# Three-stage pipelined network: token blocks, bidirectional selective scan, expert and attention tail

A Trainium2 kernel in raw Bass, and a series of changes to it. Each change is traced through the code, then its result is given.

Each call of `body` overlaps up to three stages on different groups of four sequences: `token` embeds and runs two blocks of attention and feed-forward (the first one's attention is the column `c0` from the setup), `main` runs a two-direction selective scan, and `tail` runs experts, attention and a last feed-forward stage. Every engine except sync expresses its share as generators that yield step numbers, and `drive` merges main steps with side steps in the same slot order on all four of them. `main` works in `bank[0]` to `bank[4]`, while `token` and `tail` share `A`, `B`, `C` (banks 5 to 7) and the `side` buffer. Order between engines comes from named semaphores that `tick` or a DMA's `then_inc` increments and `wait_ge` reads, counted from zero in each body. Within one engine the tail's generator is exhausted before the token's begins.

## The inputs

The reference program's inputs, by name, type and shape:

~~~text
x: int32 [64, 128]
L0_tok_emb: float32 [8000, 128]
L0_tok_pos: float32 [1, 1024, 128]
L0_tok_ln1_s: float32 [2, 128]
L0_tok_ln1_b: float32 [2, 128]
L0_tok_Wqk: float32 [2, 128, 128]
L0_tok_Wv: float32 [2, 128, 128]
L0_tok_Wo: float32 [2, 128, 128]
L0_tok_rots: float32 [2, 8, 4, 16, 32]
L0_tok_ln2_s: float32 [2, 128]
L0_tok_ln2_b: float32 [2, 128]
L0_tok_W1: float32 [2, 128, 512]
L0_tok_b1: float32 [2, 512]
L0_tok_W2: float32 [2, 512, 128]
L0_tok_b2: float32 [2, 128]
L0_attn_f_in_proj: float32 [512, 128]
L0_attn_f_conv_w: float32 [256, 1, 2]
L0_attn_f_conv_b: float32 [256]
L0_attn_f_x_proj: float32 [40, 256]
L0_attn_f_dt_w: float32 [256, 8]
L0_attn_f_dt_b: float32 [256]
L0_attn_f_A_log: float32 [256, 16]
L0_attn_f_Dskip: float32 [256]
L0_attn_f_out_proj: float32 [128, 256]
L0_attn_b_in_proj: float32 [512, 128]
L0_attn_b_conv_w: float32 [256, 1, 2]
L0_attn_b_conv_b: float32 [256]
L0_attn_b_x_proj: float32 [40, 256]
L0_attn_b_dt_w: float32 [256, 8]
L0_attn_b_dt_b: float32 [256]
L0_attn_b_A_log: float32 [256, 16]
L0_attn_b_Dskip: float32 [256]
L0_attn_b_out_proj: float32 [128, 256]
L0_attn_ffn_w1: float32 [512, 128]
L0_attn_ffn_b1: float32 [512]
L0_attn_ffn_w2: float32 [128, 512]
L0_attn_ffn_b2: float32 [128]
L0_attn_ln1_g: float32 [128]
L0_attn_ln1_b: float32 [128]
L0_attn_ln2_g: float32 [128]
L0_attn_ln2_b: float32 [128]
L0_ffn_router_w: float32 [128, 8]
L0_ffn_router_b: float32 [8]
L0_ffn_w1: float32 [8, 128, 512]
L0_ffn_b1: float32 [8, 512]
L0_ffn_w2: float32 [8, 512, 128]
L0_ffn_b2: float32 [8, 128]
L1_attn_W_Q: float32 [8, 64, 128]
L1_attn_W_K: float32 [8, 64, 128]
L1_attn_W_V: float32 [8, 64, 128]
L1_attn_W_O: float32 [128, 512]
L1_ffn_and_w1: float32 [160, 160]
L1_ffn_and_b1: float32 [160]
L1_ffn_and_w2: float32 [160, 160]
L1_ffn_and_b2: float32 [160]
L1_ffn_or_w1: float32 [160, 160]
L1_ffn_or_b1: float32 [160]
L1_ffn_or_w2: float32 [160, 160]
L1_ffn_or_b2: float32 [160]
L1_ffn_xor_w1: float32 [160, 160]
L1_ffn_xor_b1: float32 [160]
L1_ffn_xor_w2: float32 [160, 160]
L1_ffn_xor_b2: float32 [160]
~~~

## The kernel

This version passes the check below. Parts that the changes do not touch are left out, as marked.

~~~python
from contextlib import ExitStack
import numpy as np
import concourse.bass as bass
from concourse import mybir
F32 = mybir.dt.float32
BF16 = mybir.dt.bfloat16
I32 = mybir.dt.int32
ALU = mybir.AluOpType
ACT = mybir.ActivationFunctionType
AX_X = mybir.AxisListType.X
NSEQ, L, D = 64, 128, 128
SEQS = 4
T = SEQS * L
NG = NSEQ // SEQS
V = 8000
TH, TDH = 8, 16
DI, DS, DTR = 256, 16, 8
HALVES = DI // 128
NE = 8
FF = 512
NF = FF // 128
AH, ADH = 8, 64
NIB = ((16, 0, 0), (48, 1, 0), (32, 0, 1), (64, 1, 1))
GE, RESULT = 160, 64
OUT_LO, OUT_HI = 80, 96
TINY = 1e-18
ROUND = 12582912.0
END = 1 << 20
BODY_MAIN = 97
SIDE_BEGIN, SIDE_END = 0, 500
BLOB = (
    [("ident", 128), ("mean", 128), ("headsum", 128), ("pos", L),
     ("wqk0", 128), ("wqk1", 128), ("wv0", 128), ("wv1", 128), ("wo0", 128), ("wo1", 128)]
    + [(f"tw1_{l}", FF) for l in range(2)] + [(f"tw2_{l}", FF) for l in range(2)]
    + [(f"{d}in", 2 * DI) for d in "fb"] + [(f"{d}xbc", HALVES * 96) for d in "fb"]
    + [(f"{d}xdt", HALVES * DTR) for d in "fb"] + [(f"{d}dtw", DI) for d in "fb"]
    + [(f"{d}out", HALVES * 128) for d in "fb"] + [(f"{d}alog", HALVES * DS) for d in "fb"]
    + [("mw1", FF), ("mw2", FF)]
    + [("router", NE), ("routerb", NE), ("before", NE * NE), ("ew1", NE * FF), ("ew2", NE * FF)]
    + [("aq", AH * ADH), ("ak", AH * ADH), ("av", AH * ADH), ("ao", 4 * 128), ("keep", 128), ("push", 128)]
    + [("nibval", 64), ("opsel", 64), ("lw1", 3 * 128 + 96), ("lw2", 6 * 128), ("lw2t", 6 * 128)]
)
COLS = (
    ["eps", "one", "tiny", "small", "mask16", "neg16", "c0"]
    + [f"t{n}{l}" for n in ("l1s", "l1b", "l2s", "l2b", "b2") for l in range(2)]
    + [f"tb1_{l}{c}" for l in range(2) for c in range(NF)]
# ... lines 47 to 55 left out
NBLOB = n
COL = {name: i for i, name in enumerate(COLS)}
BITS = [("bcast", 2 * DS * 128), ("fieldcum", 128), ("opcode", 128), ("anyop", 128), ("mark", 128)]
# ... lines 59 to 62 left out
NBITS = n
def build(nc, ids_d, emb_d, blob_d, cols_d, bits_d, out_d, groups=NG):
    ctx = ExitStack()
    def sb(name, shape, dt=F32):
        return ctx.enter_context(nc.sbuf_tensor(name, shape, dt))
    W = sb("weights", [128, NBLOB])
    COLT = sb("columns", [128, len(COLS)])
    SEL = sb("selections", [128, NBITS], BF16)
    NEGA = sb("neg_a", [128, 2 * HALVES * DS])
    def w(name, rows=128, a=0, n=None, p0=0):
        at, width = AT[name]
        return W[p0:p0 + rows, at + a:at + a + (width if n is None else n)]
    def col(name, rows=128):
        return COLT[0:rows, COL[name]:COL[name] + 1]
    def sel(name, rows=128, a=0, n=128):
        return SEL[0:rows, BAT[name][0] + a:BAT[name][0] + a + n]
# ... lines 79 to 102 left out
    bank = [ctx.enter_context(nc.psum_tensor(f"bank{i}", [128, T], F32)) for i in range(8)]
    A, B, C = bank[5], bank[6], bank[7]
    class Semaphores(dict):
        def __missing__(self, name):
            self[name] = ctx.enter_context(nc.semaphore(name))
            return self[name]
    s = Semaphores()
    count = {}
    def tick(ins, name):
        count[name] = count.get(name, 0) + 1
        ins.then_inc(s[name], 1)
        return count[name]
    def link(eng, ins, name):
        eng.wait_ge(s[name], tick(ins, name))
    set_up = ExitStack()
    done = {x: set_up.enter_context(nc.semaphore("set_" + x)) for x in ("cols", "bits", "stage", "w", "a", "v0", "v0s", "c0", "nega", "c0s")}
    with nc.Block() as block:
# ... lines 120 to 130 left out
        def _(act):
            stage = m_s[0][:, :, :].rearrange("p a t -> p (a t)")
            for i in range(0, NBITS, 1024):
                k = min(1024, NBITS - i)
                act.wait_ge(done["stage"], 16 * (i // 1024 + 1))
                nc.scalar.activation(SEL[:, i:i + k], stage[:, 0:k], ACT.Copy).then_inc(done["bits"], 1)
            act.wait_ge(done["w"], 16)
            n = 2 * HALVES * DS
            nc.scalar.activation(NEGA[:, :], W[:, AT["falog"][0]:AT["falog"][0] + n], ACT.Exp).then_inc(done["a"], 1)
        @block.tensor
        def _(pe):
            pe.wait_ge(done["w"], 16)
            pe.wait_ge(done["cols"], 16)
            nc.tensor.matmul(A[:, 0:1], w("wv0"), col("tl1b0"), start=True, stop=True).then_inc(done["v0"], 1)
            pe.wait_ge(done["v0s"], 1)
            nc.tensor.matmul(A[:, 1:2], w("wo0"), small[:, 0:1], start=True, stop=True).then_inc(done["c0"], 1)
        @block.vector
        def _(dve):
            dve.wait_ge(done["a"], 1)
            nc.vector.tensor_scalar(NEGA[:, :], NEGA[:, :], -1.0, None, ALU.mult).then_inc(done["nega"], 1)
            dve.wait_ge(done["v0"], 1)
            nc.vector.tensor_copy(small[:, 0:1], A[:, 0:1]).then_inc(done["v0s"], 1)
            dve.wait_ge(done["c0"], 1)
            nc.vector.tensor_copy(col("c0"), A[:, 1:2]).then_inc(done["c0s"], 1)
    numbers = sorted(x.num for x in done.values())
    nc.vector.sem_clear(range(numbers[0], numbers[-1] + 1))
    nc.all_engine_barrier()
    set_up.close()
    def body(g_token, do_main, do_tail, g_out, do_token):
        count.clear()
        class Steps:
            def __init__(self, parts):
                self.gen = (t for part in parts for t in part)
                self.at = next(self.gen, END)
            def upto(self, t):
                while self.at <= t:
                    self.at = next(self.gen, END)
        def drive(main, token, tail):
            if do_main:
                m = Steps([main()])
                parts = ([tail()] if do_tail else []) + ([token()] if do_token else [])
                q = Steps(parts)
                first = TAIL0 if do_tail else TOK0
                last = TOK0 + TOKN if do_token else TAIL0 + TAILN
                for k in range(BODY_MAIN):
                    m.upto(k)
                    q.upto(first + (last - first) * (k + 1) // BODY_MAIN)
                m.upto(END - 1)
                q.upto(END - 1)
            else:
                Steps(([tail()] if do_tail else []) + ([token()] if do_token else [])).upto(END - 1)
        TQ = 3 if do_tail else 0
        TAIL0, TAILN, TOK0, TOKN = 100, 230, 400, 70
        block = nc.Block()
        with block:
            @block.tensor
            def _(pe):
                mm = nc.tensor.matmul
                def ln(p, q, t0, x, ready, bk):
                    yield t0
                    pe.wait_ge(s[ready[0]], ready[1])
                    tick(mm(bk[:, :], w("mean"), x, start=True, stop=True), p + "mean")
                    yield t0 + 3
                    pe.wait_ge(s[p + "sq"], q + 1)
                    tick(mm(bk[:, :], w("mean"), s_sq if p != "m_" else m_sq[:, :], start=True, stop=True), p + "var")
                def ffn(p, q, t0, x, w1, w2, gbuf, hb, yb, ready):
                    for c in range(NF + 1):
# ... lines 198 to 201 left out
                            if c >= 2:
                                pe.wait_ge(s[p + "g"], q * NF + c - 1)
                            tick(mm(hb[c % 2][:, :], w(w1, a=128 * c, n=128), x, start=True, stop=True), p + "h")
                        if c:
                            pe.wait_ge(s[p + "g"], q * NF + c)
                            tick(mm(yb[:, :], w(w2, a=128 * (c - 1), n=128), gbuf[:, (c - 1) % 2],
                                    start=(c == 1), stop=(c == NF)), p + "y")
                def token():
                    emb = side[:, 18]
                    y1, y2 = side[:, 4], side[:, 5]
                    gbuf = side[:, 6:8]
                    yield TOK0 + 2
                    for j in range(SEQS):
                        pe.wait_ge(s[f"t_emb{j}"], 16)
                        last = nc.tensor.transpose(A[:, j * L:(j + 1) * L], emb[:, j * D:(j + 1) * D], w("ident"))
                    tick(last, "t_embT")
                    yield from ln("l_", TQ + 0, TOK0 + 4, y1, ("t_y1", 1), A)
                    yield from ffn("t_", 0, TOK0 + 10, s_xn, "tw1_0", "tw2_0", gbuf, (A, B), C, ("l_ln", TQ + 1))
                    yield from ln("l_", TQ + 1, TOK0 + 20, y2, ("t_y2", 1), A)
                    yield TOK0 + 26
                    pe.wait_ge(s["l_ln"], TQ + 2)
                    tick(mm(A[:, :], w("wqk0"), s_xn, start=True, stop=True), "t_q")
                    tick(mm(B[:, :], w("wqk1"), s_xn, start=True, stop=True), "t_q")
                    for j in range(SEQS):
                        last = mm(C[:, j * D:(j + 1) * D], s_xn[:, j * L:(j + 1) * L], w("wv1"), start=True, stop=True)
                    tick(last, "t_v")
                    yield TOK0 + 28
                    for c, bk in enumerate((A, B)):
                        pe.wait_ge(s["t_qsq"], c + 1)
                        tick(mm(bk[:, :], w("headsum"), side[:, 8 + c], start=True, stop=True), "t_n2")
                    qa, ka, E = side[:, 14:16], side[:, 16:18], side[:, 8:10]
                    vaug = side[:, 18:20].rearrange("p a t -> p (a t)")[:, 0:SEQS * TH * 17]\
                        .rearrange("p (j h e) -> p j h e", j=SEQS, h=TH)
                    for it in range(TH + 1):
                        yield TOK0 + 32 + 2 * it
                        if it < TH:
                            c, r = it // 4, slice(32 * (it % 4), 32 * (it % 4) + 32)
                            if it == 0:
                                pe.wait_ge(s["t_ka"], 1)
                            else:
                                pe.wait_ge(s["t_e"], it)
                            for j in range(SEQS):
                                last = mm(A[:, j * L:(j + 1) * L], ka[r, c, j * L:(j + 1) * L],
                                          qa[r, c, j * L:(j + 1) * L], start=True, stop=True)
                            tick(last, "t_s")
                        if it:
                            pe.wait_ge(s["t_e"], it)
                            if it == 1:
                                pe.wait_ge(s["t_va"], 1)
                            for j in range(SEQS):
                                o = C[:, 136 * j + 17 * (it - 1):136 * j + 17 * it] if j < 3 else B[:, 17 * (it - 1):17 * it]
                                last = mm(o, E[:, (it - 1) % 2, j * L:(j + 1) * L], vaug[:, j, it - 1, :],
                                          start=True, stop=True)
                            tick(last, "t_o")
                    yield TOK0 + 51
                    pe.wait_ge(s["t_on"], 1)
                    for j in range(SEQS):
                        last = nc.tensor.transpose(A[:, j * L:(j + 1) * L], side[:, 20, j * D:(j + 1) * D], w("ident"))
                    tick(last, "t_oT")
                    yield TOK0 + 54
                    pe.wait_ge(s["t_oTs"], 1)
                    tick(mm(A[:, :], w("wo1"), side[:, 21], start=True, stop=True), "t_att")
                    yield from ln("l_", TQ + 2, TOK0 + 56, y1, ("t_y1", 2), A)
                    yield from ffn("t_", 1, TOK0 + 62, s_xn, "tw1_1", "tw2_1", gbuf, (A, B), C, ("l_ln", TQ + 3))
                def main():
                    yield from ln("m_", 0, 0, h_cur[:, :], ("m_in", 1), bank[0])
                    for d, dn in enumerate("fb"):
                        t0 = 6 + 34 * d
                        yield t0
                        if d == 0:
                            pe.wait_ge(s["m_ln"], 1)
                        else:
                            pe.wait_ge(s["m_yg"], 1)
                            pe.wait_ge(s["m_hc"], DS)
                            pe.wait_ge(s["m_bs"], DS)
                        for e in range(2 * HALVES):
                            tick(mm(bank[e][:, :], w(dn + "in", a=128 * e, n=128), m_xin[:, :], start=True, stop=True),
                                 "m_xz")
                        yield t0 + 3
                        pe.wait_ge(s["m_u"], 2 * (d + 1))
                        for h in range(HALVES):
                            mm(bank[0][0:96, :], w(dn + "xbc", a=96 * h, n=96), m_u[:, h],
                               start=(h == 0), stop=(h == HALVES - 1))
                        for h in range(HALVES):
                            last = mm(bank[1][0:DTR, :], w(dn + "xdt", a=DTR * h, n=DTR), m_u[:, h],
                                      start=(h == 0), stop=(h == HALVES - 1))
                        tick(last, "m_x")
                        yield t0 + 5
                        pe.wait_ge(s["m_dtr"], d + 1)
                        pe.wait_ge(s["m_gate"], 2 * (d + 1))
                        for h in range(HALVES):
                            tick(mm(bank[2 + h][:, :], w(dn + "dtw", rows=DTR, a=128 * h, n=128), dtr,
                                    start=True, stop=True), "m_dtp")
                        for st in range(DS + 2):
                            yield t0 + 13 + st
                            n = d * DS + st
                            if st == 0:
                                pe.wait_ge(s["m_bc"], d + 1)
                                pe.wait_ge(s["m_v"], d + 1)
                            if st < DS:
                                if st:
                                    pe.wait_ge(s["m_bs"], n)
                                tick(mm(bank[2][:, :], sel("bcast", 96, a=128 * st), bc3[:, :], start=True, stop=True),
                                     "m_b")
                                if st >= 2:
                                    pe.wait_ge(s["m_hc"], n - 1)
                                tick(mm(bank[3 + st % 2][:, :], sel("bcast", 96, a=128 * (DS + st)), bc3[:, :],
                                        start=True, stop=True), "m_c")
                            if st >= 2:
                                pe.wait_ge(s["m_hc"], n - 1)
                                for h in range(HALVES):
                                    last = mm(bank[h][:, :], w("ident"), hc[:, st % 2, h], start=(st == 2),
                                              stop=(st == DS + 1))
                                tick(last, "m_y")
                        yield t0 + 32
                        pe.wait_ge(s["m_yg"], d + 1)
                        for h in range(HALVES):
                            last = mm(bank[4][:, :], w(dn + "out", a=128 * h, n=128), m_g[:, h],
                                      start=(h == 0), stop=(h == HALVES - 1))
                        tick(last, "m_yo")
                    yield from ln("m_", 1, 74, m_xr[:, :], ("m_xr", 2), bank[0])
                    yield from ffn("mf_", 0, 80, m_x1[:, :], "mw1", "mw2", m_u, (bank[0], bank[1]), bank[2], ("m_ln", 2))
                    yield from ln("m_", 2, 90, m_xr[:, :], ("m_xr", 3), bank[0])
                def tail():
                    h2, h3 = side[:, 4], side[:, 5]
                    yield from ln("l_", 0, 100, h1c[:, :], ("e_in", 1), A)
# ... lines 328 to 359 left out
                    for i in range(8):
# ... lines 361 to 363 left out
                        if i >= 2:
                            pe.wait_ge(s["a_ke" if i % 2 else "a_qe"], i // 2)
                        tick(mm((A, B)[i % 2][:, :], w("ak" if i % 2 else "aq", a=128 * (i // 2), n=128), s_xn,
                                start=True, stop=True), "a_qk")
# ... lines 368 to 425 left out
                    for i in range(8):
# ... lines 427 to 430 left out
                        if i >= 2:
                            pe.wait_ge(s["f_rd" if i % 2 else "f_ra"], i // 2)
                        m = 128 if o < 3 else 96
                        tick(mm((B, C)[i % 2][0:m, :], w("lw1", rows=32, a=128 * o, n=m, p0=32 * r),
                                xg[32 * r:32 * r + 32], start=True, stop=True), "f_h")
                    yield 320
                    pe.wait_ge(s["f_ra"], 4)
# ... lines 438 to 441 left out
                               start=(r == 0), stop=False)
                            last = mm(bk[:, :], w("lw2t", rows=96, a=128 * (2 * o + r), n=128),
                                      side[0:96, 6 + 4 * r + 3], start=False, stop=(r == 1))
                        tick(last, "f_y")
                    yield 323
                    pe.wait_ge(s["f_out"], 1)
                    for j in range(SEQS):
                        last = nc.tensor.transpose(A[:, j * D:(j + 1) * D], side[:, 14, j * L:(j + 1) * L], w("ident"))
                    tick(last, "f_oT")
                drive(main, token, tail)
            @block.scalar
            def _(act):
                af = nc.scalar.activation
                def ln(p, q, t0, bk, xc, sq, rs):
                    yield t0 + 2
                    act.wait_ge(s[p + "xc"], q + 1)
                    tick(af(sq, xc, ACT.Square), p + "sq")
                    yield t0 + 4
                    act.wait_ge(s[p + "var"], q + 1)
                    act.preload_act_table_set("natural_log_exp_and_others")
                    link(act, af(rs, bk[:, :], ACT.Ln, bias=col("eps")), p + "lnv")
                    tick(af(rs, rs, ACT.Exp, scale=-0.5), p + "rstd")
                def ffn(p, q, t0, func, b1, gbuf, hb):
                    for c in range(NF):
                        yield t0 + 2 * c + 1
                        act.wait_ge(s[p + "h"], q * NF + c + 1)
                        if c >= 2:
                            act.wait_ge(s[p + "y"], q * NF + c - 1)
                        tick(af(gbuf[:, c % 2], hb[c % 2][:, :], func, bias=col(b1 + str(c))), p + "g")
                def token():
                    gbuf = side[:, 6:8]
                    lnb = (A, s_xc, s_sq, s_rs)
                    yield from ln("l_", TQ + 0, TOK0 + 4, *lnb)
                    yield from ffn("t_", 0, TOK0 + 10, ACT.Gelu_apprx_tanh, "tb1_0", gbuf, (A, B))
                    yield from ln("l_", TQ + 1, TOK0 + 20, *lnb)
                    yield TOK0 + 27
                    for c, bk in enumerate((A, B)):
                        act.wait_ge(s["t_q"], c + 1)
                        tick(af(side[:, 6 + c], bk[:, :], ACT.Copy), "t_qs")
                        tick(af(side[:, 8 + c], bk[:, :], ACT.Square), "t_qsq")
                    yield TOK0 + 30
                    act.wait_ge(s["t_n2c"], 2)
                    r = side[:, 12:14]
                    link(act, af(r, side[:, 10:12], ACT.Ln), "t_nrm")
                    link(act, af(r, r, ACT.Exp, scale=0.5), "t_nrm")
                    link(act, af(r, r, ACT.Ln, bias=col("small")), "t_nrm")
                    tick(af(r, r, ACT.Exp, scale=-1.0), "t_r")
                    E = side[:, 8:10]
                    for it in range(TH):
                        yield TOK0 + 33 + 2 * it
                        act.wait_ge(s["t_s"], it + 1)
                        if it >= 2:
                            act.wait_ge(s["t_o"], it - 1)
                        if it == 0:
                            act.wait_ge(s["t_ka"], 1)
                        tick(af(E[:, it % 2], A[:, :], ACT.Exp, scale=0.25), "t_e")
                    yield TOK0 + 52
                    act.wait_ge(s["t_oT"], 1)
                    tick(af(side[:, 21], A[:, :], ACT.Copy), "t_oTs")
                    yield from ln("l_", TQ + 2, TOK0 + 56, *lnb)
                    yield from ffn("t_", 1, TOK0 + 62, ACT.Gelu_apprx_tanh, "tb1_1", gbuf, (A, B))
                def main():
                    lnb = (bank[0], m_xc[:, :], m_sq[:, :], m_rs[:, :])
                    yield from ln("m_", 0, 0, *lnb)
                    for d, dn in enumerate("fb"):
                        t0 = 6 + 34 * d
                        yield t0 + 1
                        for h in range(HALVES):
                            act.wait_ge(s["m_xz"], 4 * d + 3 + h)
                            if d:
                                act.wait_ge(s["m_yo"], d)
                            tick(af(m_g[:, h], bank[2 + h][:, :], ACT.Silu), "m_gate")
                        yield t0 + 2
                        for h in range(HALVES):
                            act.wait_ge(s["m_cv"], 2 * d + h + 1)
                            tick(af(m_u[:, h], m_l[:, h], ACT.Silu), "m_u")
                        yield t0 + 4
                        act.wait_ge(s["m_x"], d + 1)
                        if d:
                            act.wait_ge(s["m_c"], DS * d)
                        tick(af(dtr, bank[1][0:DTR, :], ACT.Copy), "m_dtr")
                        tick(af(bc3[:, :], bank[0][0:96, :], ACT.Copy), "m_b1")
                        yield t0 + 6
                        act.wait_ge(s["m_r1"], d + 1)
                        tick(af(mid, m_xc[0:96, :], ACT.Copy), "m_mid")
                        yield t0 + 7
                        act.wait_ge(s["m_v"], d + 1)
                        act.preload_act_table_set("natural_log_exp_and_others")
                        link(act, af(m_e[:, :, :], m_dt[:, :, :], ACT.Abs), "m_sp")
                        link(act, af(m_e[:, :, :], m_e[:, :, :], ACT.Exp, scale=-1.0), "m_ex")
                        tick(af(m_d[:, :, :], m_e[:, :, :], ACT.Identity, scale=-0.5, bias=col("one")), "m_lo")
                        tick(af(m_l[:, :, :], m_e[:, :, :], ACT.Ln, bias=col("one")), "m_l1")
                        lo = 1 - d
                        for st in range(DS):
                            yield t0 + 13 + st
                            n = d * DS + st
                            if st == 0:
                                act.wait_ge(s["m_dtu"], d + 1)
                            act.preload_act_table_set("natural_log_exp_and_others")
                            if st >= 2:
                                act.wait_ge(s["m_scan"], n - 1)
                            for h in range(HALVES):
                                a = (2 * d + h) * DS + st
                                o = da[:, st % 2, h].rearrange("p (j t) -> p j t", j=SEQS)
                                i = m_dt[:, h].rearrange("p (j t) -> p j t", j=SEQS)
                                last = af(o[:, :, lo:lo + L - 1], i[:, :, lo:lo + L - 1], ACT.Exp,
                                          scale=NEGA[:, a:a + 1])
                            tick(last, "m_da")
                            act.wait_ge(s["m_b"], n + 1)
                            if n >= 2:
                                act.wait_ge(s["m_dbu"], n - 1)
                            tick(af(bs[:, st % 2], bank[2][:, :], ACT.Copy), "m_bs")
                    yield from ln("m_", 1, 74, *lnb)
                    yield from ffn("mf_", 0, 80, ACT.Gelu, "mb1_", m_u, (bank[0], bank[1]))
                    yield from ln("m_", 2, 90, *lnb)
                def tail():
# ... lines 558 to 561 left out
                    lg = side[:, 12, 0:SEQS * NE]
                    tick(af(lg, lg, ACT.Exp), "e_ex")
                    yield 111
                    act.wait_ge(s["e_cT"], 1)
                    tick(af(side[0:NE, 10], B[0:NE, :], ACT.Copy), "e_cTs")
                    gbuf = side[:, 6:8]
                    for n in range(NE * NF + 1):
# ... lines 569 to 575 left out
                        if n < NE * NF:
                            act.wait_ge(s["e_h"], n + 1)
                            if n >= 2:
                                act.wait_ge(s["e_y"], n - 1)
                            tick(af(gbuf[:, n % 2], A[:, :], ACT.Gelu, bias=col(f"eb1_{n // NF}{n % NF}")), "e_g")
                    yield from ln("l_", 1, 200, *lnb)
                    q, v = side[:, 6:10], side[:, 14:18]
                    for j in range(4):
                        yield 207 + 2 * j
                        act.wait_ge(s["a_qk"], 2 * j + 1)
                        tick(af(q[:, j], A[:, :], ACT.Copy), "a_qe")
                        act.wait_ge(s["a_v"], j + 1)
                        tick(af(v[:, j], C[:, :], ACT.Copy), "a_ve")
                    ms, E, ET = side[:, 18], side[:, 19], side[:, 20]
                    for i in range(2 * SEQS + 1):
                        yield 217 + 4 * i
                        if i:
                            act.wait_ge(s["a_T"], i)
                            if i >= 2:
                                act.wait_ge(s["a_z"], i - 1)
                            tick(af(ET, B[:, :], ACT.Copy), "a_et")
                        yield 218 + 4 * i
                        if i < 2 * SEQS:
                            act.preload_act_table_set("natural_log_exp_and_others")
                            act.wait_ge(s["a_nb"], i + 1)
                            if i:
                                act.wait_ge(s["a_T"], i)
                            for h in range(4):
                                last = af(E[:, h * L:(h + 1) * L], ms[:, h * L:(h + 1) * L], ACT.Exp, scale=0.125,
                                          bias=small[:, 8 + h:9 + h], accum_out=small[:, 16 + h:17 + h])
                            tick(last, "a_e")
                    yield from ln("l_", 2, 300, *lnb)
                    yield 310
                    act.wait_ge(s["f_xg"], 1)
                    tick(af(side[0:64, 18], A[0:64, :], ACT.Copy), "f_xgs")
                    for i in range(0, 8, 2):
                        yield 312 + i
                        o = i % 4
                        act.wait_ge(s["f_h"], i + 1)
                        tick(af(side[:, 6 + i], B[:, :], ACT.Relu, bias=col(f"lb1_{o}")), "f_ra")
                    yield 321
# ... lines 617 to 620 left out
                    act.wait_ge(s["f_oT"], 1)
                    tick(af(side[:, 23], A[:, :], ACT.Copy), "f_osb")
                drive(main, token, tail)
            @block.vector
            def _(dve):
                tt, ts, stt = nc.vector.tensor_tensor, nc.vector.tensor_scalar, nc.vector.scalar_tensor_tensor
                def ln(p, q, t0, bk, x, xc, rs, out, g=None, b=None):
                    yield t0 + 1
                    dve.wait_ge(s[p + "mean"], q + 1)
                    tick(tt(xc, x, bk[:, :], ALU.subtract), p + "xc")
                    yield t0 + 5
                    dve.wait_ge(s[p + "rstd"], q + 1)
                    if g is None:
                        link(dve, tt(out, xc, rs, ALU.mult), p + "ln")
                    else:
                        link(dve, tt(out, xc, rs, ALU.mult), p + "lnm")
                        link(dve, ts(out, out, col(g), col(b), ALU.mult, ALU.add), p + "ln")
                def token():
                    y1, y2 = side[:, 4], side[:, 5]
                    yield TOK0
                    dve.wait_ge(s["t_ids"], 16)
                    link(dve, ts(idxf[:, 0], idx[:, :], float(-V), float(V - 1), ALU.max, ALU.min), "t_ix")
                    link(dve, ts(idxf[:, 1], idxf[:, 0], 0.0, float(V), ALU.is_lt, ALU.mult), "t_ix")
                    link(dve, tt(idx2[:, :], idxf[:, 0], idxf[:, 1], ALU.add), "t_rows")
                    yield TOK0 + 3
                    dve.wait_ge(s["t_embT"], 1)
                    pos = w("pos").rearrange("p (a t) -> p a t", a=1).to_broadcast([128, SEQS, L])
                    link(dve, stt(y1.rearrange("p (j t) -> p j t", j=SEQS), A[:, :].rearrange("p (j t) -> p j t", j=SEQS),
                                  col("c0"), pos, ALU.add, ALU.add), "t_y1")
                    lnb = (s_xc, s_rs, s_xn)
                    yield from ln("l_", TQ + 0, TOK0 + 4, A, y1, *lnb, "tl2s0", "tl2b0")
                    yield TOK0 + 19
                    dve.wait_ge(s["t_y"], NF)
                    link(dve, ts(y2, C[:, :], col("tb20"), None, ALU.add), "t_y2")
                    yield from ln("l_", TQ + 1, TOK0 + 20, A, y2, *lnb, "tl1s1", "tl1b1")
                    yield TOK0 + 27
                    vaug = side[:, 18:20].rearrange("p a t -> p (a t)")[:, 0:SEQS * TH * 17]\
                        .rearrange("p (j h e) -> p j h e", j=SEQS, h=TH)
                    dve.wait_ge(s["t_v"], 1)
                    nc.vector.memset(vaug[:, :, :, 16:17], 1.0)
                    for j in range(SEQS):
                        last = nc.vector.tensor_copy(vaug[:, j, :, 0:16],
                                                     C[:, j * D:(j + 1) * D].rearrange("p (h e) -> p h e", h=TH))
                    tick(last, "t_va")
                    yield TOK0 + 29
                    for c, bk in enumerate((A, B)):
                        dve.wait_ge(s["t_n2"], c + 1)
                        tick(ts(side[:, 10 + c], bk[:, :], TINY, None, ALU.max), "t_n2c")
                    yield TOK0 + 31
                    dve.wait_ge(s["t_r"], 1)
                    dve.wait_ge(s["t_qs"], 2)
                    q, n2, r, tmp, qa, ka = (side[:, a:a + 2] for a in (6, 10, 12, 8, 14, 16))
                    link(dve, tt(tmp, n2, r, ALU.mult), "t_kq")
                    link(dve, tt(ka, q, r, ALU.mult), "t_kq")
                    link(dve, stt(qa, tmp, col("mask16"), q, ALU.mult, ALU.add), "t_kq")
                    link(dve, ts(ka, ka, col("neg16"), None, ALU.add), "t_ka")
                    yield TOK0 + 50
                    dve.wait_ge(s["t_o"], TH)
                    on = side[:, 20].rearrange("p (j h e) -> p j h e", j=SEQS, h=TH)
                    rc = small[:, 32:64].rearrange("p (j h e) -> p j h e", j=SEQS, e=1)
                    for j in range(SEQS):
                        o = (C[:, 136 * j:136 * j + 136] if j < 3 else B[:, 0:136]).rearrange("p (h e) -> p h e", h=TH)
                        link(dve, nc.vector.reciprocal(rc[:, j], o[:, :, 16:17]), "t_rc")
                        last = tt(on[:, j], o[:, :, 0:16], rc[:, j].to_broadcast([128, TH, 16]), ALU.mult)
                    tick(last, "t_on")
                    yield TOK0 + 55
                    dve.wait_ge(s["t_att"], 1)
                    link(dve, tt(y1, A[:, :], y1, ALU.add), "t_y1")
                    yield from ln("l_", TQ + 2, TOK0 + 56, A, y1, *lnb, "tl2s1", "tl2b1")
                    yield TOK0 + 71
                    dve.wait_ge(s["t_y"], 2 * NF)
                    link(dve, stt(y2, C[:, :], col("tb21"), y2, ALU.add, ALU.add), "t_y2")
                    link(dve, tt(y2, y1, y2, ALU.add), "t_y2")
                    tick(ts(h_next[:, :], y2, 0.5, None, ALU.mult), "t_out")
                def main():
# ... lines 696 to 762 left out
                    tick(tt(h1[:, :], m_x1[:, :], h_cur[:, :], ALU.add), "m_out")
                def tail():
                    h2, h3 = side[:, 4], side[:, 5]
                    lnb = (s_xc, s_rs, s_xn)
# ... lines 767 to 841 left out
                    yield 306
                    tick(ts(bits[:, 0:T], s_xn, 0.5, None, ALU.is_gt), "f_b")
                    link(dve, ts(bits[:, T:2 * T], s_xn, 0.5, None, ALU.is_ge), "f_b")
                    yield 308
                    first, mor, mand, active = side[:, 14], side[:, 15].bitcast(I32), side[:, 16].bitcast(I32), side[:, 17]
                    dve.wait_ge(s["f_cnt"], 3)
                    tick(stt(first, A[:, :], 0.0, bits[:, 0:T], ALU.is_equal, ALU.mult), "f_mask")
                    tick(ts(mor, B[:, :], 1.0, None, ALU.is_equal), "f_mask")
                    tick(ts(mand, B[:, :], 1.5, None, ALU.is_gt), "f_mask")
                    link(dve, ts(active, C[:, :], 4.5, None, ALU.is_gt), "f_mask")
                    for i in range(1, 8, 2):
                        yield 312 + i
                        m = 128 if i % 4 < 3 else 96
                        dve.wait_ge(s["f_h"], i + 1)
                        tick(ts(side[0:m, 6 + i], C[0:m, :], col(f"lb1_{i % 4}", m), 0.0, ALU.add, ALU.max), "f_rd")
                    yield 322
# ... lines 858 to 864 left out
                    link(dve, tt(yx, yx, active, ALU.mult), "f_s")
                    link(dve, tt(first, h3, s_xn, ALU.add), "f_s")
                    link(dve, tt(first, first, yx, ALU.add), "f_out")
                if do_main:
                    tick(nc.vector.tensor_copy(h_cur[:, :], h_next[:, :]), "m_in")
                if do_tail:
                    tick(nc.vector.tensor_copy(h1c[:, :], h1[:, :]), "e_in")
                if do_main:
                    dve.wait_ge(s["m_in"], 1)
                if do_tail:
                    dve.wait_ge(s["e_in"], 1)
                drive(main, token, tail)
            @block.gpsimd
            def _(pool):
                def token():
                    yield TOK0 + 1
                    pool.wait_ge(s["t_rows"], 1)
                    for j in range(SEQS):
                        pool.indirect_dma_start(
                            out=side[:, 18, j * D:(j + 1) * D], out_offset=None, in_=emb_d,
                            in_offset=bass.IndirectOffsetOnAxis(ap=idx2[:, j:j + 1], axis=0)).then_inc(s[f"t_emb{j}"], 16)
                    yield END - 1
                    for j in range(SEQS):
                        pool.wait_ge(s[f"t_emb{j}"], 16)
                    for j in range(SEQS):
                        pool.dma_reset(range(s[f"t_emb{j}"].num, s[f"t_emb{j}"].num + 1))
                def main():
                    for d in range(2):
                        t0 = 6 + 34 * d
                        yield t0 + 9
                        pool.wait_ge(s["m_lo"], d + 1)
                        tick(nc.gpsimd.tensor_tensor(m_d[:, :, :], m_d[:, :, :], m_e[:, :, :], ALU.mult), "m_low")
                        for st in range(DS):
                            yield t0 + 13 + st
                            n = d * DS + st
                            if st == 0:
                                pool.wait_ge(s["m_dtu"], d + 1)
                            pool.wait_ge(s["m_bs"], n + 1)
                            if st >= 2:
                                pool.wait_ge(s["m_scan"], n - 1)
                            b = bs[:, st % 2].rearrange("p (a t) -> p a t", a=1).to_broadcast([128, HALVES, T])
                            tick(nc.gpsimd.tensor_tensor(dbu[st % 2][:, :, :], m_dtu[:, :, :], b, ALU.mult), "m_dbu")
                def tail():
                    return iter(())
                drive(main, token, tail)
            @block.sync
            def _(sp):
                if do_token:
                    sp.dma_start(idx[:, :], ids_d[:, bass.ds(g_token * SEQS, SEQS)]).then_inc(s["t_ids"], 16)
                if do_tail:
                    sp.wait_ge(s["f_osb"], 1)
                    sp.dma_start(out_d[bass.ds(g_out * SEQS, SEQS)].rearrange("j t d -> t j d"),
                                 side[:, 23].rearrange("p (j d) -> p j d", j=SEQS)).then_inc(s["f_done"], 16)
                    sp.wait_ge(s["f_done"], 16)
# ... lines 919 to 929 left out
def lay_out(x):
    blob = np.zeros((128, NBLOB), np.float32)
    cols = np.zeros((128, len(COLS)), np.float32)
    bits = np.zeros((128, NBITS), np.float32)
    def put(name, a, p0=0, at=0):
        a = a.reshape(a.shape[0], -1)
        blob[p0:p0 + a.shape[0], AT[name][0] + at:AT[name][0] + at + a.shape[1]] = a
    def chunks(a):
        return a.reshape(-1, 128, a.shape[1]).transpose(1, 0, 2).reshape(128, -1)
    def c(name, a):
        cols[0:np.size(a), COL[name]] = a
    put("ident", np.eye(128))
    put("mean", np.full((128, 128), 1 / 128))
    put("headsum", np.kron(np.eye(4), np.ones((32, 32))))
    put("pos", x["L0_tok_pos"][0, 0:L].T)
    for h in range(TH):
        put(f"wqk{h // 4}", x["L0_tok_Wqk"][1][:, h * TDH:(h + 1) * TDH], at=32 * (h % 4))
    for l in range(2):
        put(f"wv{l}", x["L0_tok_Wv"][l])
        put(f"wo{l}", x["L0_tok_Wo"][l])
        put(f"tw1_{l}", x["L0_tok_W1"][l])
        put(f"tw2_{l}", chunks(x["L0_tok_W2"][l]))
        for n, k in (("l1s", "ln1_s"), ("l1b", "ln1_b"), ("l2s", "ln2_s"), ("l2b", "ln2_b"), ("b2", "b2")):
            c(f"t{n}{l}", x["L0_tok_" + k][l])
        for i in range(NF):
            c(f"tb1_{l}{i}", x["L0_tok_b1"][l][128 * i:128 * i + 128])
    c("eps", np.full(128, 1e-5))
    c("one", np.ones(128))
    c("tiny", np.full(128, TINY))
    c("small", np.full(128, 1e-6))
    row16 = (np.arange(128) % 32 == TDH).astype(np.float32)
    c("mask16", row16)
    c("neg16", np.where(row16 > 0, -1.0, 0.0))
    for d in "fb":
        p = f"L0_attn_{d}_"
        put(d + "in", x[p + "in_proj"].T)
        xp, dtw, al, ow = x[p + "x_proj"].T, x[p + "dt_w"].T, x[p + "A_log"], x[p + "out_proj"].T
        put(d + "dtw", dtw)
        put(d + "out", chunks(ow))
        put(d + "alog", chunks(al))
# ... lines 970 to 986 left out
    put("routerb", np.broadcast_to(x["L0_ffn_router_b"], (128, NE)))
    put("before", np.broadcast_to(np.tril(np.ones((NE, NE)), -1).reshape(1, -1), (128, NE * NE)))
    for e in range(NE):
        put("ew1", x["L0_ffn_w1"][e], at=FF * e)
# ... lines 991 to 997 left out
    put("ao", chunks(x["L1_attn_W_O"].T))
    put("keep", np.tril(np.ones((128, 128))))
    put("push", np.where(np.tril(np.ones((128, 128)), -1) > 0, -1e10, 0.0))
    nib, ops = np.zeros((128, 64)), np.zeros((128, 64))
    cum = np.zeros((128, 128))
# ... lines 1003 to 1043 left out
def kernel(**inputs):
# ... lines 1045 to 1051 left out
    args = [nc.dram_tensor(k, a.shape, mybir.dt.from_np(a.dtype), kind="ExternalInput").ap() for k, a in arrays.items()]
    out = nc.dram_tensor("out", (NSEQ, L, D), F32, kind="ExternalOutput").ap()
# ... lines 1054 to 1057 left out
~~~

## The check

Each version is built for the chip and then run in the instruction-level simulator with its race detector on. The run must end, and the outputs must be finite and agree with the reference within bounds. A version can fail by a data race (a PSUM bank conflict among them), a semaphore race, a deadlock, NaN or inf, wrong values, a read of memory that it has not written, or a refusal by the build. The simulator fills memory that was never written with NaN and refuses most reads of bytes that still belong to an earlier tile.

## Change 1, to the kernel above

~~~diff
--- before.py
+++ after.py
@@ -27,7 +27,11 @@
 ROUND = 12582912.0
 END = 1 << 20
 BODY_MAIN = 97
-SIDE_BEGIN, SIDE_END = 0, 500
+TOK0 = 400
+TAIL_STEPS = list(range(100, 179)) + list(range(200, 256)) + list(range(300, 325))
+TOKEN_STEPS = list(range(TOK0, TOK0 + 72))
+WEIGHT = [4.0 if (6 + 13 <= k < 6 + 31 or 40 + 13 <= k < 40 + 31) else 1.5 for k in range(BODY_MAIN)]
+SHARE = [sum(WEIGHT[:k + 1]) / sum(WEIGHT) for k in range(BODY_MAIN)]
 BLOB = (
     [("ident", 128), ("mean", 128), ("headsum", 128), ("pos", L),
      ("wqk0", 128), ("wqk1", 128), ("wv0", 128), ("wv1", 128), ("wo0", 128), ("wo1", 128)]
@@ -166,21 +170,16 @@
                 while self.at <= t:
                     self.at = next(self.gen, END)
         def drive(main, token, tail):
+            side_steps = (TAIL_STEPS if do_tail else []) + (TOKEN_STEPS if do_token else [])
+            q = Steps(([tail()] if do_tail else []) + ([token()] if do_token else []))
             if do_main:
                 m = Steps([main()])
-                parts = ([tail()] if do_tail else []) + ([token()] if do_token else [])
-                q = Steps(parts)
-                first = TAIL0 if do_tail else TOK0
-                last = TOK0 + TOKN if do_token else TAIL0 + TAILN
                 for k in range(BODY_MAIN):
                     m.upto(k)
-                    q.upto(first + (last - first) * (k + 1) // BODY_MAIN)
+                    q.upto(side_steps[int(len(side_steps) * SHARE[k]) - 1])
                 m.upto(END - 1)
-                q.upto(END - 1)
-            else:
-                Steps(([tail()] if do_tail else []) + ([token()] if do_token else [])).upto(END - 1)
+            q.upto(END - 1)
         TQ = 3 if do_tail else 0
-        TAIL0, TAILN, TOK0, TOKN = 100, 230, 400, 70
         block = nc.Block()
         with block:
             @block.tensor
@@ -211,6 +210,8 @@
                     y1, y2 = side[:, 4], side[:, 5]
                     gbuf = side[:, 6:8]
                     yield TOK0 + 2
+                    if do_tail:
+                        pe.wait_ge(s["f_osb"], 1)
                     for j in range(SEQS):
                         pe.wait_ge(s[f"t_emb{j}"], 16)
                         last = nc.tensor.transpose(A[:, j * L:(j + 1) * L], emb[:, j * D:(j + 1) * D], w("ident"))
@@ -451,14 +452,21 @@
                 drive(main, token, tail)
             @block.scalar
             def _(act):
-                af = nc.scalar.activation
+                held = [None]
+                def af(out, in_, func, **more):
+                    if func in (ACT.Exp, ACT.Ln):
+                        if held[0] != "exp":
+                            act.preload_act_table_set("natural_log_exp_and_others")
+                        held[0] = "exp"
+                    elif func in (ACT.Gelu, ACT.Gelu_apprx_tanh, ACT.Silu):
+                        held[0] = func
+                    return nc.scalar.activation(out, in_, func, **more)
                 def ln(p, q, t0, bk, xc, sq, rs):
                     yield t0 + 2
                     act.wait_ge(s[p + "xc"], q + 1)
                     tick(af(sq, xc, ACT.Square), p + "sq")
                     yield t0 + 4
                     act.wait_ge(s[p + "var"], q + 1)
-                    act.preload_act_table_set("natural_log_exp_and_others")
                     link(act, af(rs, bk[:, :], ACT.Ln, bias=col("eps")), p + "lnv")
                     tick(af(rs, rs, ACT.Exp, scale=-0.5), p + "rstd")
                 def ffn(p, q, t0, func, b1, gbuf, hb):
@@ -526,7 +534,6 @@
                         tick(af(mid, m_xc[0:96, :], ACT.Copy), "m_mid")
                         yield t0 + 7
                         act.wait_ge(s["m_v"], d + 1)
-                        act.preload_act_table_set("natural_log_exp_and_others")
                         link(act, af(m_e[:, :, :], m_dt[:, :, :], ACT.Abs), "m_sp")
                         link(act, af(m_e[:, :, :], m_e[:, :, :], ACT.Exp, scale=-1.0), "m_ex")
                         tick(af(m_d[:, :, :], m_e[:, :, :], ACT.Identity, scale=-0.5, bias=col("one")), "m_lo")
@@ -537,7 +544,6 @@
                             n = d * DS + st
                             if st == 0:
                                 act.wait_ge(s["m_dtu"], d + 1)
-                            act.preload_act_table_set("natural_log_exp_and_others")
                             if st >= 2:
                                 act.wait_ge(s["m_scan"], n - 1)
                             for h in range(HALVES):
@@ -596,7 +602,6 @@
                             tick(af(ET, B[:, :], ACT.Copy), "a_et")
                         yield 218 + 4 * i
                         if i < 2 * SEQS:
-                            act.preload_act_table_set("natural_log_exp_and_others")
                             act.wait_ge(s["a_nb"], i + 1)
                             if i:
                                 act.wait_ge(s["a_T"], i)
@@ -879,6 +884,8 @@
                 def token():
                     yield TOK0 + 1
                     pool.wait_ge(s["t_rows"], 1)
+                    if do_tail:
+                        pool.wait_ge(s["f_h"], 8)
                     for j in range(SEQS):
                         pool.indirect_dma_start(
                             out=side[:, 18, j * D:(j + 1) * D], out_offset=None, in_=emb_d,
~~~

The change re-paces the side stream through `side_steps` and `SHARE`, adds tail-dependent waits on `f_osb` and `f_h`, and moves table preloads into an `af` wrapper tracking `held`. Two things are to be checked: whether the waits order the tail's last uses of `A` and `side[:, 18]` before `token` overwrites them, and whether every Exp or Ln runs with its set loaded when `held[0]` skips the preload.

The tail's last read of `A` is the copy that ticks `f_osb` once, and PE now waits for 1 before its transposes into `A`. `f_xgs` writes `side[0:64, 18]`, the `f_h` matmuls read `xg`, and Pool waits for `f_h` at 8. Eight increments exist and all eight are needed, so every such matmul is finished before a gather starts. Both waits stand under `do_tail`, and tail steps are emitted before token steps on every engine, so their producers are already queued. With token and main alone, slot 0 computes `int(72 * SHARE[0]) - 1`, which is -1 and selects the last step. All engines emit the token early alike, so no circle forms.

`held` starts at `None` in each block and changes as `af` emits, which is ACT's queue order. Gelu and Silu calls overwrite it, so the next Exp or Ln preloads again. The Trainium skill ("ScalarE: Activation LUTs") says a back-end pass puts a load before every activation that needs one. A skipped preload therefore leaves no Exp or Ln without its table.

Verdict: it passes the check.

Result: the version passed the check.

## Change 2, on top of change 1

~~~diff
--- before.py
+++ after.py
@@ -210,8 +210,6 @@
                     y1, y2 = side[:, 4], side[:, 5]
                     gbuf = side[:, 6:8]
                     yield TOK0 + 2
-                    if do_tail:
-                        pe.wait_ge(s["f_osb"], 1)
                     for j in range(SEQS):
                         pe.wait_ge(s[f"t_emb{j}"], 16)
                         last = nc.tensor.transpose(A[:, j * L:(j + 1) * L], emb[:, j * D:(j + 1) * D], w("ident"))
~~~

The change removes PE's wait on `f_osb` ahead of the token's embedding transposes into `A`. Two things are to be checked: whether the scalar engine's `f_osb` copy out of `A` is ordered before those transposes by a remaining wait, and whether the chain through `t_rows`, `f_h` and `t_emb{j}`, or main's interleaved `m_bs` and `m_hc` waits, implies that copy has finished.

ACT ticks `f_osb` on its copy of `A[:, :]` into `side[:, 23]`, after waiting for the `f_oT` that PE ticks past `yield 323`. With the wait gone, only SP still waits on `f_osb`, and SP merely stores the result. PE's transposes into `A` now wait only for `t_emb{j}` at 16.

Those gathers follow `t_rows` from DVE and `f_h` from PE, and neither lies behind the copy. For the main waits, the side list has 160 + 72 = 232 steps. Slot 61 ends at 322, slot 62 emits 323 to `TOK0 + 1`, and slot 63 emits `TOK0 + 2`. PE's main step in slot 63 has `n` 26 and waits for `m_bs` at 26. ACT emits that increment in `m.upto(62)`, ahead of slot 62's side work, to which the copy belongs. Its `m_hc` wait is 25, an older state step.

PE thus knows ACT only up to the activation before the copy, and may write bank 5 while ACT reads it. The Trainium skill ("PSUM — Partial Sum Buffer") calls such overlap on one bank and quadrant a collision.

Verdict: it fails with a data race.

Result: the version failed with a data race.

~~~text
PsumBankConflict: PSUM bank conflict (core 0): PE WRITE(bank5) and the earlier Activation READ(bank5) both use PSUM bank 5, partitions 0-31, and nothing orders them: the earlier instruction is Activation instruction #416 and engine PE is only synchronized with Activation instructions through #415. Two engines may not access one 2048-byte PSUM bank within the same 32-partition quadrant at the same time, reads included and whether or not their bytes overlap (here partitions 0-127 on Activation and 0-127 on PE): the bank is one single-ported RAM per partition and the hardware does not arbitrate. On trn2 the NEFF runs to completion and NRT reports TRAINIUM_NC_ERROR_TYPE_PSUM_COLLISION (NRT_EXEC_COMPLETED_WITH_ERR, code 1004), a colliding read can return corrupted data and a colliding Activation or DVE write is mostly dropped; measured for every pairing of a PE write, an Activation read or write and a DVE read or write in one block, clean across quadrants and across banks. Order the two with a semaphore wait, or put them on different banks. (neuron-cc's scheduler fences such pairs, in a pass concourse does not run; Tile serializes the accesses to each PSUM bank.)
[cut]
~~~

## Change 3, on top of change 1

~~~diff
--- before.py
+++ after.py
@@ -452,15 +452,7 @@
                 drive(main, token, tail)
             @block.scalar
             def _(act):
-                held = [None]
-                def af(out, in_, func, **more):
-                    if func in (ACT.Exp, ACT.Ln):
-                        if held[0] != "exp":
-                            act.preload_act_table_set("natural_log_exp_and_others")
-                        held[0] = "exp"
-                    elif func in (ACT.Gelu, ACT.Gelu_apprx_tanh, ACT.Silu):
-                        held[0] = func
-                    return nc.scalar.activation(out, in_, func, **more)
+                af = nc.scalar.activation
                 def ln(p, q, t0, bk, xc, sq, rs):
                     yield t0 + 2
                     act.wait_ge(s[p + "xc"], q + 1)
@@ -602,6 +594,7 @@
                             tick(af(ET, B[:, :], ACT.Copy), "a_et")
                         yield 218 + 4 * i
                         if i < 2 * SEQS:
+                            act.preload_act_table_set("natural_log_exp_and_others")
                             act.wait_ge(s["a_nb"], i + 1)
                             if i:
                                 act.wait_ge(s["a_T"], i)
@@ -884,8 +877,6 @@
                 def token():
                     yield TOK0 + 1
                     pool.wait_ge(s["t_rows"], 1)
-                    if do_tail:
-                        pool.wait_ge(s["f_h"], 8)
                     for j in range(SEQS):
                         pool.indirect_dma_start(
                             out=side[:, 18, j * D:(j + 1) * D], out_offset=None, in_=emb_d,
~~~

The change restores plain `nc.scalar.activation` as `af`, leaves an explicit preload only before the `a_e` exponentials, and drops the pool's wait on `f_h`. Two things are to be checked: whether `t_rows` alone implies that all eight `f_h` matmuls have finished before the gathers write `side[:, 18]`, and whether every other Exp and Ln executes with a table set that contains it.

DVE's tail loop `for i in range(1, 8, 2)` executes `dve.wait_ge(s["f_h"], i + 1)`, so it waits for 2, 4, 6 and finally 8. `Steps` chains `tail()` before `token()` in one generator, so that last wait stands in DVE's stream ahead of the instruction that ticks `t_rows`. Eight `f_h` increments exist, one per matmul, so `t_rows` at 1 implies that all eight reads of `xg` are done. Pool's wait on `t_rows` therefore still orders the gathers into `side[:, 18]` behind them. The `f_osb` wait that protects `A` remains on PE.

Plain `af` leaves `ln`, `t_nrm`, `t_e`, `m_ex`, `m_l1` and `m_da` without an explicit preload. The setup block's Exp into `NEGA` never had one, and no printed Silu or Gelu has one either. The Trainium skill ("ScalarE: Activation LUTs") says a back-end pass puts a load before every activation that needs one. Each Exp and Ln thus still finds its table without the preload.

Verdict: it passes the check.

Result: the version passed the check.

## Change 4, on top of change 1

~~~diff
--- before.py
+++ after.py
@@ -170,16 +170,21 @@
                 while self.at <= t:
                     self.at = next(self.gen, END)
         def drive(main, token, tail):
-            side_steps = (TAIL_STEPS if do_tail else []) + (TOKEN_STEPS if do_token else [])
-            q = Steps(([tail()] if do_tail else []) + ([token()] if do_token else []))
             if do_main:
                 m = Steps([main()])
+                parts = ([tail()] if do_tail else []) + ([token()] if do_token else [])
+                q = Steps(parts)
+                first = TAIL0 if do_tail else TOK0
+                last = TOK0 + TOKN if do_token else TAIL0 + TAILN
                 for k in range(BODY_MAIN):
                     m.upto(k)
-                    q.upto(side_steps[int(len(side_steps) * SHARE[k]) - 1])
+                    q.upto(first + (last - first) * (k + 1) // BODY_MAIN)
                 m.upto(END - 1)
-            q.upto(END - 1)
+                q.upto(END - 1)
+            else:
+                Steps(([tail()] if do_tail else []) + ([token()] if do_token else [])).upto(END - 1)
         TQ = 3 if do_tail else 0
+        TAIL0, TAILN, TOK0, TOKN = 100, 230, 400, 70
         block = nc.Block()
         with block:
             @block.tensor
~~~

The change returns `drive` to linear pacing with local `TAIL0`, `TAILN`, `TOK0` and `TOKN`, keeping the `held` wrapper and the added waits. Two things are to be checked: whether the waits on `f_osb` and `f_h` close no cycle between engines in the restored emission order, and whether `held[0]` matches the active table set at each Exp or Ln under that interleaving.

The names `TAIL0`, `TAILN`, `TOK0` and `TOKN` are assigned in `body` before any engine calls `drive`, so the closures find them. With tail and token present, slot `k` runs side steps up to `100 + 370 * (k + 1) // 97` on every engine. PE's eighth `f_h` matmul stands before `yield 320`, which slot 57 reaches, and `f_oT` at 323 is emitted in slot 58. Pool's wait for `f_h` at 8 is at 401, slot 78, and PE's wait for `f_osb` is at 402, slot 79. ACT's copy is in the tail, which its generator finishes before the token. Each producer is therefore queued under an earlier step than its waiter, and no circle closes. Bodies without a tail skip both waits.

`af` changes `held[0]` at the moment it emits an activation, so the record follows ACT's in-order queue under any pacing. When the tail's `e_g` Gelu falls between two `m_da` Exps, `held[0]` becomes `ACT.Gelu` and the second Exp preloads. Between consecutive Exp or Ln calls with no Gelu or Silu, the set holding both stays recorded.

Verdict: it passes the check.

Result: the version passed the check.
